# A change to a kernel

A Trainium2 kernel in raw Bass. Each change is traced through the code before it is run; then its result is given, and at the end why.

## The kernel

This version passes the check below.

~~~python
import concourse.bass as bass
from concourse import mybir
from contextlib import ExitStack
P = 128
QUAD = 32
def dlrm_tower_kernel(nc, dense, ids, tables, W1, b1, W2, b2, W3, y):
    fp32, fp32r, fp16, i32 = mybir.dt.float32, mybir.dt.float32r, mybir.dt.float16, mybir.dt.int32
    ALU = mybir.AluOpType
    ACT = mybir.ActivationFunctionType
    B, D = dense.shape
    F = len(tables)
    N = F + 1
    H1, H2 = W2.shape
    TILES = B // P
    PAIRS = TILES // 2
    PAIR_ROWS = N * (N - 1) // 2
    LANES = P // QUAD
    MQ = -(-(N - 1) // LANES)
    Z = MQ + 1
    UNITS = 4
    UG = P // LANES // UNITS
    BANK = 512
    HC1, HC2 = H1 // P, H2 // P
    LOOKUP = (13, 16, 19, 4, 11)
    GROUPS = ((0, 1, 2, 3), (5, 6, 7, 8), (20, 21, 22, 23), (9, 10, 14, 17), (12, 15, 18), (24, 25, 26))
    NG, GROUP, NL = len(GROUPS), len(GROUPS[0]), len(LOOKUP)
    assert sorted(LOOKUP + sum(GROUPS, ())) == list(range(N)) and GROUPS[0][0] == 0
    ROWS = tables[LOOKUP[0] - 1].shape[0]
    assert all(tables[n - 1].shape[0] == ROWS for n in LOOKUP)
    LC = -(-ROWS // P)
    LP = ROWS // LC
    assert LP * LC == ROWS
    JOBS = [(0, 1), (2,), (3,), (4,)]
    JOB_OF = {x: g for g, job in enumerate(JOBS) for x in job}
    SLOT = {x: job.index(x) for job in JOBS for x in job}
    assert sorted(JOB_OF) == list(range(NL))
    NJ = len(JOBS)
    NEXT = 38
    SHARE = 12
    OHB = 4
    def runs(features):
        out, a = [], 0
        while a < len(features):
            e = a + 1
            step = features[e] - features[a] if e < len(features) else 1
            while e < len(features) and step > 0 and features[e] - features[e - 1] == step:
                e += 1
            out.append((a, features[a], features[e - 1] + 1, step if e > a + 1 else 1, e - a))
            a = e
        return out
    def columns(q):
        return min(MQ, N - 1 - MQ * q)
    def pair_row(n, m):
        return D + n * (2 * N - n - 1) // 2 + (m - n - 1)
    pair_runs = []
    for n in range(N - 1):
        for q in range(LANES):
            lo = max(0, n - MQ * q)
            if pair_runs and lo == 0 and columns(q) == MQ and pair_runs[-1][:3] == (n, 0, MQ):
                last = pair_runs[-1]
                pair_runs[-1] = (n, 0, MQ, last[3], last[4] + 1)
            elif lo < columns(q):
                pair_runs.append((n, lo, columns(q), q, 1))
    def uses_of(jobs):
        first = [("T", 0, k) for k in range(NG)]
        second = [("T", 1, k) for k in range(NG)]
        if not jobs:
            return first + second
        return first + [("J", 0)] + second + [("J", g) for g in range(1, NJ)]
    PRO = [("J", g) for g in range(NJ)]
    STEADY = len(uses_of(True))
    assert len(PRO) % 2 == 0 and STEADY % 2 == 0
    ctx = ExitStack()
    with ctx:
        def sb(name, shape, dt=fp32):
            return ctx.enter_context(nc.sbuf_tensor(name, shape, dt))
        def pb(name, shape):
            return ctx.enter_context(nc.psum_tensor(name, shape, fp32))
        def sem(name):
            return ctx.enter_context(nc.semaphore(name))
        ident = sb("ident", [P, P])
        ident16 = sb("ident16", [P, P], fp16)
        w_dense = sb("w_dense", [D, H1])
        w_dense2 = sb("w_dense2", [D, H1])
        w1_h = sb("w1_h", [P, Z, H1])
        w1_l = sb("w1_l", [P, Z, H1])
        w2_sb = sb("w2_sb", [P, HC1, H2])
        w3_sb = sb("w3_sb", [P, HC2])
        b1_sb = sb("b1_sb", [P, HC1])
        b2_sb = sb("b2_sb", [P, HC2])
        early = sb("early", [P, 3 * LC * D])
        stage = early[0:LP, :].rearrange("p (x c) -> p x c", x=3)
        tab_h = sb("tab_h", [LP, NL, LC, D])
        tab_l = sb("tab_l", [LP, NL, LC, D])
        row_i = sb("row_i", [LP, LC], i32)
        row = sb("row", [LP, LC])
        ids_all = sb("ids_all", [P, TILES, F], i32)
        ids16 = sb("ids16", [P, NL, TILES], fp16)
        onehot = sb("onehot", [LP, OHB, LC, 2 * P])
        stash = sb("stash", [D, NL, 2 * P])
        idx = sb("idx", [P, 2, F], i32)
        emb = sb("emb", [P, 2, NG, GROUP, D])
        featT = sb("featT", [D, 2, P, QUAD])
        z_raw = early[:, 0:Z * 2 * P].rearrange("p (z s) -> p z s", z=Z)
        z_h = sb("z_h", [P, Z, 2 * P])
        z_l = sb("z_l", [P, Z, 2 * P])
        h1 = early[:, Z * 2 * P:(Z + HC1) * 2 * P].rearrange("p (c s) -> p c s", c=HC1)
        h2 = sb("h2", [P, HC2, 2 * P])
        w_pair = featT[:, 1].rearrange("p s f -> p (s f)")[:, 0:MQ * H1].rearrange("p (m h) -> p m h", m=MQ)
        y_sb = sb("y_sb", [P, TILES])
        ps_t = pb("ps_t", [P, 2, BANK])
        ps_g = pb("ps_g", [P, 2, UG, P])
        ps_m = pb("ps_m", [P, BANK])
        ps_id = pb("ps_id", [P, 2, 2 * P])
        s_wd, s_wp, s_w2, s_ids = sem("s_wd"), sem("s_wp"), sem("s_w2"), sem("s_ids")
        s_stage = [sem(f"s_stage{x}") for x in range(3)]
        s_gather = [[sem(f"s_gather{b}_{k}") for k in range(NG)] for b in range(2)]
        s_idx = [sem(f"s_idx{b}") for b in range(2)]
        s_dense = [sem(f"s_dense{b}") for b in range(2)]
        s_open = sem("s_open")
        s_gathered = sem("s_gathered")
        s_out = sem("s_out")
        s_zero, s_zero_feat, s_ident0, s_ident, s_ident16, s_row0, s_row, s_ids16, s_wsum = (
            sem(n) for n in ("s_zero", "s_zero_feat", "s_ident0", "s_ident", "s_ident16", "s_row0", "s_row",
                             "s_ids16", "s_wsum"))
        s_w1_h, s_w1_l, s_zero_z = sem("s_w1_h"), sem("s_w1_l"), sem("s_zero_z")
        s_tab_h, s_tab_l = sem("s_tab_h"), sem("s_tab_l")
        s_tr, s_gram, s_p1, s_p2, s_py = (sem(n) for n in ("s_tr", "s_gram", "s_p1", "s_p2", "s_py"))
        s_id, s_looked = sem("s_id"), sem("s_looked")
        s_use_v, s_use_a, s_dt = sem("s_use_v"), sem("s_use_a"), sem("s_dt")
        s_onehot, s_placed = sem("s_onehot"), sem("s_placed")
        s_gram_v, s_gram_a = sem("s_gram_v"), sem("s_gram_a")
        s_z_h, s_z_l = sem("s_z_h"), sem("s_z_l")
        s_h1, s_h2, s_y = sem("s_h1"), sem("s_h2"), sem("s_y")
        block = ctx.enter_context(nc.Block())
        dense_t = dense.rearrange("(p t) d -> t p d", t=TILES)
        ids_t = ids.rearrange("(p t) f -> t p f", t=TILES)
        def unit_move(b, u, j, q):
            c = columns(q)
            m0 = (N - 1) * j + MQ * q
            s0 = b * P + u * UG * LANES + j
            return (z_raw[QUAD * q:QUAD * (q + 1), 0:c, s0:s0 + LANES * (UG - 1) + 1:LANES]
                    .rearrange("p m g -> p g m"),
                    ps_g[QUAD * j:QUAD * (j + 1), u % 2, :, m0:m0 + c])
        def group_moves(bank, b, k):
            return [(featT[:, b, :, f0:end:step].rearrange("p s f -> p f s"),
                     ps_t[:, bank, a * P:(a + n) * P].rearrange("p (f s) -> p f s", s=P))
                    for a, f0, end, step, n in runs(GROUPS[k])]
        def stash_moves(b):
            return [(featT[:, b, :, f0:end:step].rearrange("p s f -> p f s"),
                     stash[:, a:a + n, b * P:(b + 1) * P])
                    for a, f0, end, step, n in runs(LOOKUP)]
        def job_move(bank, g):
            n = len(JOBS[g])
            return (stash[:, JOBS[g][0]:JOBS[g][0] + n, :].rearrange("p x s -> p (x s)"),
                    ps_t[:, bank, 0:n * 2 * P])
        def all_pairs(eng, pair):
            pair(0, True, True)
            with eng.Fori(1, PAIRS - 1) as i:
                pair(i, False, True)
            pair(PAIRS - 1, False, False)
        def place(use, i, jobs):
            p = uses_of(jobs).index(use)
            return p % 2, len(PRO) // 2 + STEADY // 2 * i + p // 2
        def gathers(k):
            return sum(n > 0 for n in GROUPS[k])
        def transposed(i, b, k):
            return (2 * i + b) * NG + k + 1
        def looked_up(g, r):
            return NL * r + JOBS[g][-1] + 1
        def out1(i, c):
            half, slot = divmod(c, HC1 // 2)
            bank = ps_t[:, half, :] if final(i) else ps_m
            return bank[:, slot * 2 * P:(slot + 1) * 2 * P]
        def out2(i, c):
            if final(i) and c:
                return ps_g[:, 0, 0:2, :].rearrange("p a s -> p (a s)")
            return ps_m[:, c * 2 * P:(c + 1) * 2 * P]
        def final(i):
            return isinstance(i, int) and i == PAIRS - 1
        def z_raw_free(eng, i, b):
            if isinstance(i, int) and i == 0:
                eng.wait_ge(s_tab_h, NL)
                eng.wait_ge(s_tab_l, NL)
            else:
                eng.wait_ge(s_z_h, 2 * i + b - 1)
                eng.wait_ge(s_z_l, 2 * i + b - 1)
        @block.sync
        def _(sp):
            def load_idx(i, b):
                if not isinstance(i, int) or i:
                    for k in range(NG):
                        sp.wait_ge(s_gather[b][k], 16 * gathers(k) * i)
                        sp.sem_inc(s_gathered, 1)
                sp.dma_start(idx[:, b, :], ids_t[2 * i + b]).then_inc(s_idx[b], 16)
            def load_dense(i, b):
                if not isinstance(i, int) or i:
                    sp.wait_ge(s_tr, transposed(i - 1, b, NG - 1))
                sp.dma_start(emb[:, b, 0, 0, :], dense_t[2 * i + b]).then_inc(s_dense[b], 16)
            def load_table(x):
                if x >= 3:
                    sp.wait_ge(s_tab_h, x - 2)
                    sp.wait_ge(s_tab_l, x - 2)
                sp.dma_start(stage[:, x % 3, :],
                             tables[LOOKUP[x] - 1].rearrange("(p c) d -> p (c d)", c=LC)).then_inc(s_stage[x % 3], 16)
            load_idx(0, 0)
            load_dense(0, 0)
            sp.dma_start(ids_all[:], ids.rearrange("(p t) f -> p t f", t=TILES)).then_inc(s_ids, 16)
            load_table(0)
            load_table(1)
            load_idx(0, 1)
            load_dense(0, 1)
            load_table(2)
            sp.dma_start(w_dense[:], W1[0:D, :]).then_inc(s_wd, 16)
            sp.dma_start(w_dense2[:], W1[D + PAIR_ROWS:D + PAIR_ROWS + D, :]).then_inc(s_wd, 16)
            sp.wait_ge(s_zero, 1)
            for z, (n, lo, hi, q, count) in enumerate(pair_runs):
                if z and z % SHARE == 0 and 2 + z // SHARE < NL:
                    load_table(2 + z // SHARE)
                if z == NEXT:
                    load_idx(1, 0)
                r = pair_row(n, 1 + MQ * q + lo)
                part = QUAD * q + n
                sp.dma_start(w_pair[part:part + QUAD * (count - 1) + 1:QUAD, lo:hi, :],
                             W1[r:r + (hi - lo) * count, :].rearrange("(a r) h -> a r h", a=count)
                             ).then_inc(s_wp, 16)
            sp.dma_start(w2_sb[:], W2.rearrange("(c p) n -> p c n", p=P)).then_inc(s_w2, 16)
            with nc.allow_non_contiguous_dma(reason="bias and last-layer vectors, 4 bytes a partition"):
                sp.dma_start(b1_sb[:], b1.rearrange("(c p) -> p c", p=P)).then_inc(s_w2, 16)
                sp.dma_start(b2_sb[:], b2.rearrange("(c p) -> p c", p=P)).then_inc(s_w2, 16)
                sp.dma_start(w3_sb[:], W3.rearrange("(c p) o -> p (c o)", p=P)).then_inc(s_w2, 16)
            load_dense(1, 0)
            with sp.Fori(1, PAIRS - 1) as i:
                load_idx(i, 1)
                load_dense(i, 1)
                load_idx(i + 1, 0)
                load_dense(i + 1, 0)
            load_idx(PAIRS - 1, 1)
            load_dense(PAIRS - 1, 1)
            sp.wait_ge(s_y, PAIRS)
            sp.dma_start(y.rearrange("(p t) o -> p (t o)", t=TILES), y_sb[:]).then_inc(s_out, 16)
            sp.wait_ge(s_out, 16)
        @block.gpsimd
        def _(pool):
            pool.memset(ident[:], 0.0).then_inc(s_ident0, 1)
            pool.wait_ge(s_ident0, 1)
            pool.affine_select(out=ident[:], in_=ident[:], compare_op=ALU.not_equal, fill=1.0, base=0,
                               pattern=[[-1, P]], channel_multiplier=1).then_inc(s_ident, 1)
            pool.iota(row_i[:], pattern=[[1, LC]], base=0, channel_multiplier=LC).then_inc(s_row0, 1)
            pool.memset(w_pair[:], 0.0).then_inc(s_zero, 1)
            def tile(i, b):
                if not isinstance(i, int) or i:
                    pool.wait_ge(s_tr, transposed(i - 1, b, NG - 1))
                pool.wait_ge(s_idx[b], 16 * (i + 1))
                pool.sem_inc(s_open, 1)
                for k in range(NG):
                    for x, n in enumerate(GROUPS[k]):
                        if n:
                            pool.indirect_dma_start(
                                emb[:, b, k, x, :], None, tables[n - 1][:, :],
                                bass.IndirectOffsetOnAxis(ap=idx[:, b, n - 1:n], axis=0),
                            ).then_inc(s_gather[b][k], 16)
            for b in range(2):
                tile(0, b)
            with pool.Fori(1, PAIRS) as i:
                for b in range(2):
                    tile(i, b)
        @block.vector
        def _(dve):
            nc.vector.memset(featT[:, 0, :, N:QUAD], 0.0).then_inc(s_zero_feat, 1)
            dve.wait_ge(s_row0, 1)
            nc.vector.tensor_copy(row[:], row_i[:]).then_inc(s_row, 1)
            dve.wait_ge(s_ident, 1)
            nc.vector.tensor_copy(ident16[:], ident[:]).then_inc(s_ident16, 1)
            dve.wait_ge(s_ids, 16)
            for x, n in enumerate(LOOKUP):
                nc.vector.tensor_copy(ids16[:, x, :], ids_all[:, :, n - 1]).then_inc(s_ids16, 1)
            dve.wait_ge(s_row, 1)
            def one_hots(x, r):
                dve.wait_ge(s_id, NJ * r + JOB_OF[x] + 1)
                before = NL * r + x - OHB + 1 if x >= OHB else NL * (r - 1) + (x + OHB if x + OHB < NL else x) + 1
                if x >= OHB or not (isinstance(r, int) and r == 0):
                    dve.wait_ge(s_looked, before)
                for c in range(LC):
                    last = nc.vector.tensor_scalar(onehot[:, x % OHB, c, :].bitcast(fp32r), ps_id[0:LP, SLOT[x], :],
                                                   row[:, c:c + 1], None, ALU.is_equal)
                last.then_inc(s_onehot, 1)
            def evacuate(use, i, jobs):
                bank, _ = place(use, i, jobs)
                if bank:
                    return
                if use[0] == "J":
                    dve.wait_ge(s_looked, looked_up(use[1], i + 1))
                    dve.wait_ge(s_placed, 2 * (i + 1))
                    nc.vector.tensor_copy(*job_move(0, use[1])).then_inc(s_use_v, 1)
                    return
                _, b, k = use
                dve.wait_ge(s_tr, transposed(i, b, k))
                if k == 0:
                    z_raw_free(dve, i, b)
                    nc.vector.tensor_copy(z_raw[:, MQ, b * P:(b + 1) * P], ps_t[:, 0, 0:P]).then_inc(s_dt, 1)
                for move in group_moves(0, b, k):
                    last = nc.vector.tensor_copy(*move)
                last.then_inc(s_use_v, 1)
            def gram(i, b, units):
                t = 2 * i + b
                if units[0] == 0:
                    z_raw_free(dve, i, b)
                for u in units:
                    dve.wait_ge(s_gram, t * UNITS + u + 1)
                    for j in (0, 1):
                        for q in range(LANES):
                            last = nc.vector.tensor_copy(*unit_move(b, u, j, q))
                    last.then_inc(s_gram_v, 1)
            def split(i, b):
                cols = slice(b * P, (b + 1) * P)
                dve.wait_ge(s_z_h, 2 * i + b + 1)
                nc.vector.tensor_tensor(z_l[:, :, cols].bitcast(fp32r), z_raw[:, :, cols], z_h[:, :, cols],
                                        ALU.subtract).then_inc(s_z_l, 1)
            for g in range(NJ):
                for x in JOBS[g]:
                    one_hots(x, 0)
                for x in JOBS[g]:
                    dve.wait_ge(s_stage[x % 3], 16 * (x // 3 + 1))
                    dve.wait_ge(s_tab_h, x + 1)
                    nc.vector.tensor_tensor(tab_l[:, x].rearrange("p c d -> p (c d)").bitcast(fp32r), stage[:, x % 3, :],
                                            tab_h[:, x].rearrange("p c d -> p (c d)"), ALU.subtract).then_inc(s_tab_l, 1)
                if g % 2:
                    dve.wait_ge(s_looked, looked_up(g - 1, 0))
                    nc.vector.tensor_copy(*job_move(0, g - 1)).then_inc(s_use_v, 1)
            dve.wait_ge(s_tab_l, NL)
            for mm in range(MQ):
                for q in range(LANES):
                    if mm == columns(q):
                        nc.vector.memset(z_raw[QUAD * q:QUAD * (q + 1), mm:MQ, :], 0.0).then_inc(s_zero_z, 1)
            dve.wait_ge(s_wd, 32)
            nc.vector.tensor_tensor(w_dense[:], w_dense[:], w_dense2[:], ALU.add).then_inc(s_wsum, 1)
            def split_weights():
                dve.wait_ge(s_wsum, 1)
                dve.wait_ge(s_w1_h, 2)
                nc.vector.tensor_tensor(w1_l[:, MQ, :].bitcast(fp32r), w_dense[:], w1_h[:, MQ, :], ALU.subtract)
                nc.vector.tensor_tensor(w1_l[:, 0:MQ, :].bitcast(fp32r), w_pair, w1_h[:, 0:MQ, :],
                                        ALU.subtract).then_inc(s_w1_l, 1)
                dve.wait_ge(s_w1_l, 1)
                nc.vector.memset(featT[:, 1, :, N:QUAD], 0.0).then_inc(s_zero_feat, 1)
            def pair(i, first, jobs):
                evacuate(("T", 0, 0), i, jobs)
                evacuate(("T", 0, 1), i, jobs)
                if jobs:
                    one_hots(JOBS[0][0], i + 1)
                evacuate(("T", 0, 2), i, jobs)
                evacuate(("T", 0, 3), i, jobs)
                if jobs:
                    one_hots(JOBS[0][1], i + 1)
                evacuate(("T", 0, 4), i, jobs)
                evacuate(("T", 0, 5), i, jobs)
                if jobs:
                    one_hots(JOBS[1][0], i + 1)
                    if first:
                        split_weights()
                    evacuate(("J", 0), i, jobs)
                    if not first:
                        one_hots(JOBS[2][0], i + 1)
                gram(i, 0, range(UNITS))
                if first:
                    one_hots(JOBS[2][0], i + 1)
                for k in range(NG):
                    evacuate(("T", 1, k), i, jobs)
                if jobs:
                    evacuate(("J", 1), i, jobs)
                    one_hots(JOBS[3][0], i + 1)
                split(i, 0)
                gram(i, 1, range(UNITS))
                if jobs:
                    evacuate(("J", 2), i, jobs)
                split(i, 1)
            all_pairs(dve, pair)
        @block.scalar
        def _(act):
            for x in range(NL):
                act.wait_ge(s_stage[x % 3], 16 * (x // 3 + 1))
                nc.scalar.copy(tab_h[:, x].rearrange("p c d -> p (c d)").bitcast(fp32r),
                               stage[:, x % 3, :]).then_inc(s_tab_h, 1)
                if x == JOBS[2][-1]:
                    act.wait_ge(s_looked, looked_up(1, 0))
                    nc.scalar.copy(*job_move(1, 1)).then_inc(s_use_a, 1)
            act.wait_ge(s_looked, looked_up(3, 0))
            nc.scalar.copy(*job_move(1, 3)).then_inc(s_use_a, 1)
            def evacuate(use, i, jobs):
                bank, _ = place(use, i, jobs)
                if not bank:
                    return
                if use[0] == "J":
                    act.wait_ge(s_looked, looked_up(use[1], i + 1))
                    act.wait_ge(s_placed, 2 * (i + 1))
                    nc.scalar.copy(*job_move(1, use[1])).then_inc(s_use_a, 1)
                    return
                _, b, k = use
                act.wait_ge(s_tr, transposed(i, b, k))
                if k == 0:
                    z_raw_free(act, i, b)
                    nc.scalar.copy(z_raw[:, MQ, b * P:(b + 1) * P], ps_t[:, 1, 0:P]).then_inc(s_dt, 1)
                for move in group_moves(1, b, k):
                    last = nc.scalar.copy(*move)
                last.then_inc(s_use_a, 1)
            def gram(i, b, units):
                t = 2 * i + b
                if units[0] == 0:
                    z_raw_free(act, i, b)
                for u in units:
                    act.wait_ge(s_gram, t * UNITS + u + 1)
                    for j in (2, 3):
                        for q in range(LANES):
                            last = nc.scalar.copy(*unit_move(b, u, j, q))
                    last.then_inc(s_gram_a, 1)
            def move_stash(b):
                for move in stash_moves(b):
                    last = nc.scalar.copy(*move)
                last.then_inc(s_placed, 1)
            def split_weights():
                act.wait_ge(s_wsum, 1)
                nc.scalar.copy(w1_h[:, MQ, :].bitcast(fp32r), w_dense[:]).then_inc(s_w1_h, 1)
                act.wait_ge(s_wp, 16 * len(pair_runs))
                nc.scalar.copy(w1_h[:, 0:MQ, :].bitcast(fp32r), w_pair).then_inc(s_w1_h, 1)
                act.wait_ge(s_w1_l, 1)
                move_stash(1)
            def split(i, b):
                t = 2 * i + b
                cols = slice(b * P, (b + 1) * P)
                if isinstance(i, int) and i == 0:
                    act.wait_ge(s_zero_z, 1)
                else:
                    act.wait_ge(s_p1, 2 * i)
                act.wait_ge(s_dt, t + 1)
                act.wait_ge(s_gram_v, (t + 1) * UNITS)
                act.wait_ge(s_gram_a, (t + 1) * UNITS)
                nc.scalar.copy(z_h[:, :, cols].bitcast(fp32r), z_raw[:, :, cols]).then_inc(s_z_h, 1)
            def relu1(i, half):
                act.wait_ge(s_p1, 2 * i + half + 1)
                for c in range(HC1 // 2):
                    c1 = HC1 // 2 * half + c
                    last = nc.scalar.activation(h1[:, c1, :], out1(i, c1), ACT.Relu,
                                                bias=b1_sb[:, c1:c1 + 1])
                last.then_inc(s_h1, 1)
            def relu2(i):
                act.wait_ge(s_p2, i + 1)
                for c in range(HC2):
                    last = nc.scalar.activation(h2[:, c, :], out2(i, c), ACT.Relu,
                                                bias=b2_sb[:, c:c + 1])
                last.then_inc(s_h2, 1)
            def take_y(i):
                act.wait_ge(s_py, i + 1)
                nc.scalar.copy(y_sb[:, bass.ds(2 * i, 2)], ps_m[:, 0:2]).then_inc(s_y, 1)
            def pair(i, first, jobs):
                act.wait_ge(s_use_v, len(PRO) // 2 + STEADY // 2 * i)
                act.wait_ge(s_use_a, len(PRO) // 2 + STEADY // 2 * i)
                if not first:
                    act.wait_ge(s_gram, 2 * i * UNITS)
                evacuate(("T", 0, 0), i, jobs)
                evacuate(("T", 0, 1), i, jobs)
                move_stash(0)
                if not first:
                    move_stash(1)
                for k in range(2, NG - 1):
                    evacuate(("T", 0, k), i, jobs)
                if not first:
                    relu1(i - 1, 0)
                evacuate(("T", 0, NG - 1), i, jobs)
                if first:
                    split_weights()
                if not first:
                    relu1(i - 1, 1)
                gram(i, 0, range(UNITS))
                for k in range(NG):
                    evacuate(("T", 1, k), i, jobs)
                split(i, 0)
                if not first and jobs:
                    relu2(i - 1)
                if jobs:
                    evacuate(("J", 1), i, jobs)
                if first:
                    act.wait_ge(s_w2, 64)
                elif jobs:
                    take_y(i - 1)
                gram(i, 1, range(UNITS))
                split(i, 1)
                if jobs:
                    evacuate(("J", 3), i, jobs)
                else:
                    relu2(i - 1)
                    take_y(i - 1)
            all_pairs(act, pair)
            for half in range(2):
                relu1(PAIRS - 1, half)
            relu2(PAIRS - 1)
            take_y(PAIRS - 1)
        @block.tensor
        def _(pe):
            pe.wait_ge(s_ident16, 1)
            pe.wait_ge(s_ids16, NL)
            def spread_ids(g, r):
                if g >= 1 or not (isinstance(r, int) and r == 0):
                    pe.wait_ge(s_onehot, NL * r + JOBS[g][0])
                for x in JOBS[g]:
                    for b in range(2):
                        last = nc.tensor.matmul(ps_id[:, SLOT[x], b * P:(b + 1) * P],
                                                ids16[:, x, bass.ds(2 * r + b, 1)].to_broadcast([P, P]),
                                                ident16[:], start=True, stop=True)
                last.then_inc(s_id, 1)
            def lookup(g, r, bank, freed, some=(0, 1)):
                if some[0] == 0 and not (isinstance(freed, int) and freed == 0):
                    pe.wait_ge(s_use_a if bank else s_use_v, freed)
                for x in JOBS[g][some[0]:some[-1] + 1]:
                    if isinstance(r, int) and r == 0:
                        pe.wait_ge(s_tab_h, x + 1)
                        pe.wait_ge(s_tab_l, x + 1)
                    pe.wait_ge(s_onehot, NL * r + x + 1)
                    out = ps_t[:, bank, SLOT[x] * 2 * P:(SLOT[x] + 1) * 2 * P]
                    for c in range(LC):
                        for part in (tab_h, tab_l):
                            last = nc.tensor.matmul(out, part[:, x, c, :].bitcast(fp32r),
                                                    onehot[:, x % OHB, c, :].bitcast(fp32r),
                                                    start=(c == 0 and part is tab_h),
                                                    stop=(c == LC - 1 and part is tab_l))
                    last.then_inc(s_looked, 1)
            def job(g, i, some=(0, 1)):
                bank, freed = place(("J", g), i, True)
                lookup(g, i + 1, bank, freed, some)
            def transposes(i, b, jobs, groups):
                for k in groups:
                    bank, freed = place(("T", b, k), i, jobs)
                    pe.wait_ge(s_use_a if bank else s_use_v, freed)
                    if k == 0:
                        pe.wait_ge(s_dense[b], 16 * (i + 1))
                    pe.wait_ge(s_gather[b][k], 16 * gathers(k) * (i + 1))
                    for x in range(len(GROUPS[k])):
                        last = nc.tensor.transpose(ps_t[:, bank, x * P:(x + 1) * P], emb[:, b, k, x, :], ident[:])
                    last.then_inc(s_tr, 1)
            def gram(i, b, units, jobs):
                t = 2 * i + b
                if units[0] == 0:
                    for k in (NG - 2, NG - 1):
                        bank, freed = place(("T", b, k), i, jobs)
                        pe.wait_ge(s_use_a if bank else s_use_v, freed + 1)
                    pe.wait_ge(s_placed, t + 1)
                    if isinstance(t, int) and t < 2:
                        pe.wait_ge(s_zero_feat, t + 1)
                for u in units:
                    if not isinstance(t, int) or t * UNITS + u >= 2:
                        pe.wait_ge(s_gram_v, t * UNITS + u - 1)
                        pe.wait_ge(s_gram_a, t * UNITS + u - 1)
                    for g in range(UG):
                        s0 = (u * UG + g) * LANES
                        last = nc.tensor.matmul(ps_g[:, u % 2, g, 0:LANES * (N - 1)],
                                                featT[:, b, s0:s0 + LANES, :],
                                                featT[:, b, s0:s0 + LANES, 1:N], start=True, stop=True)
                    last.then_inc(s_gram, 1)
            def layer1(i, c):
                half, slot = divmod(c, HC1 // 2)
                if slot == 0:
                    if final(i):
                        pe.wait_ge(s_use_v, len(PRO) // 2 + (STEADY * (PAIRS - 1) + 2 * NG) // 2)
                        pe.wait_ge(s_use_a, len(PRO) // 2 + (STEADY * (PAIRS - 1) + 2 * NG) // 2)
                    elif half:
                        pe.wait_ge(s_h1, 2 * i + 1)
                    elif not isinstance(i, int) or i:
                        pe.wait_ge(s_y, i)
                if c == 0:
                    pe.wait_ge(s_z_h, 2 * i + 2)
                cols = slice(c * P, (c + 1) * P)
                products = [(w, z_h, zz) for zz in range(Z) for w in (w1_h, w1_l)] + [(w1_h, z_l, zz) for zz in range(Z)]
                for k, (w, z, zz) in enumerate(products):
                    if c == 0 and k == 2 * Z:
                        pe.wait_ge(s_z_l, 2 * i + 2)
                    last = nc.tensor.matmul(out1(i, c), w[:, zz, cols].bitcast(fp32r),
                                            z[:, zz, :].bitcast(fp32r), start=(k == 0), stop=(k == len(products) - 1))
                if slot == HC1 // 2 - 1:
                    last.then_inc(s_p1, 1)
            def layer2(i, c2, some=range(HC1)):
                if c2 == 0 and not final(i):
                    pe.wait_ge(s_h1, 2 * i + 2)
                for c in some:
                    last = nc.tensor.matmul(out2(i, c2), w2_sb[:, c, c2 * P:(c2 + 1) * P],
                                            h1[:, c, :], start=(c == 0), stop=(c == HC1 - 1))
                if c2 == HC2 - 1 and some[-1] == HC1 - 1:
                    last.then_inc(s_p2, 1)
            def layer3(i):
                pe.wait_ge(s_h2, i + 1)
                for b in range(2):
                    for c2 in range(HC2):
                        last = nc.tensor.matmul(ps_m[:, b:b + 1], h2[:, c2, b * P:(b + 1) * P], w3_sb[:, c2:c2 + 1],
                                                start=(c2 == 0), stop=(c2 == HC2 - 1))
                last.then_inc(s_py, 1)
            spread_ids(0, 0)
            for g in range(NJ):
                if g + 1 < NJ:
                    spread_ids(g + 1, 0)
                lookup(g, 0, g % 2, g // 2)
            def pair(i, first, jobs):
                if jobs:
                    spread_ids(0, i + 1)
                transposes(i, 0, jobs, (0, 1))
                if not first:
                    layer1(i - 1, 0)
                transposes(i, 0, jobs, (2, 3))
                if not first:
                    layer1(i - 1, 1)
                transposes(i, 0, jobs, range(4, NG))
                if not first:
                    layer1(i - 1, 2)
                if jobs:
                    spread_ids(1, i + 1)
                    job(0, i)
                    if not first:
                        spread_ids(2, i + 1)
                if not first:
                    layer1(i - 1, 3)
                gram(i, 0, range(UNITS), jobs)
                if jobs:
                    spread_ids(2 if first else 3, i + 1)
                transposes(i, 1, jobs, (0, 1))
                if not first:
                    layer2(i - 1, 0)
                transposes(i, 1, jobs, (2, 3))
                if not first and jobs:
                    layer2(i - 1, 1, range(HC1 // 2))
                transposes(i, 1, jobs, range(4, NG))
                if not first and jobs:
                    layer2(i - 1, 1, range(HC1 // 2, HC1))
                if jobs:
                    job(1, i)
                    if first:
                        spread_ids(3, i + 1)
                if not first and jobs:
                    layer3(i - 1)
                gram(i, 1, range(UNITS), jobs)
                if jobs:
                    job(2, i)
                    job(3, i)
                if first:
                    pe.wait_ge(s_w1_h, 2)
                    pe.wait_ge(s_w1_l, 1)
                    pe.wait_ge(s_w2, 64)
            all_pairs(pe, pair)
            layer2(PAIRS - 2, 1)
            layer1(PAIRS - 1, 0)
            layer3(PAIRS - 2)
            for c in range(1, HC1):
                layer1(PAIRS - 1, c)
            pe.wait_ge(s_y, PAIRS - 1)
            pe.wait_ge(s_gram_v, TILES * UNITS)
            pe.wait_ge(s_gram_a, TILES * UNITS)
            for c in range(HC1):
                if c % (HC1 // 2) == 0:
                    pe.wait_ge(s_h1, 2 * (PAIRS - 1) + c // (HC1 // 2) + 1)
                for c2 in range(HC2):
                    layer2(PAIRS - 1, c2, (c,))
            layer3(PAIRS - 1)
_F = 26
_INS = (['r_dense_features', 'ids'] + [f'tbl_{f}' for f in range(_F)]
        + ['W_top1', 'b_top1', 'W_top2', 'b_top2', 'W_top3'])
def kernel(**inputs):
    import numpy as _np
    import concourse.bacc as _bacc
    from concourse import mybir as _mybir
    from concourse.bass_utils import run_bass_kernel_spmd as _run
    nc = _bacc.Bacc("TRN2", target_bir_lowering=False, num_devices=1)
    arrays, args = {}, []
    for name in _INS:
        a = _np.ascontiguousarray(inputs[name])
        arrays[f"in_{name}_dram"] = a
        args.append(nc.dram_tensor(f"in_{name}_dram", a.shape, _mybir.dt.from_np(a.dtype), kind="ExternalInput").ap())
    batch = inputs['r_dense_features'].shape[0]
    out = nc.dram_tensor("out_0_dram", (batch, 1), _mybir.dt.float32, kind="ExternalOutput").ap()
    dlrm_tower_kernel(nc, args[0], args[1], args[2:2 + _F], *args[2 + _F:], out)
    r = _run(nc, [arrays], core_ids=[0])
    return r.results[0]["out_0_dram"]
~~~

## The check

Each version is built for the chip and then run in the instruction-level simulator with its race detector on. The run must end, and the outputs must be finite and agree with the reference within bounds. A version can fail by a data race, a semaphore race, a deadlock, NaN or inf, wrong values, a read of memory that it has not written, or a refusal by the build. The simulator fills memory that was never written with NaN and refuses most reads of bytes that still belong to an earlier tile.

## Change 1, to the kernel above

~~~diff
--- before.py
+++ after.py
@@ -38,6 +38,8 @@
     NEXT = 38
     SHARE = 12
     OHB = 4
+    BY_DVE, BY_ACT, BUFFER0 = (0, 2, 4), (1, 3), (0, 1, 2, 3, 2)
+    assert sorted(BY_DVE + BY_ACT) == list(range(NL)) and len(BY_DVE) == 3 and len(BY_ACT) == 2
     def runs(features):
         out, a = [], 0
         while a < len(features):
@@ -94,6 +96,7 @@
         tab_l = sb("tab_l", [LP, NL, LC, D])
         row_i = sb("row_i", [LP, LC], i32)
         row = sb("row", [LP, LC])
+        minus_row = sb("minus_row", [LP, LC])
         ids_all = sb("ids_all", [P, TILES, F], i32)
         ids16 = sb("ids16", [P, NL, TILES], fp16)
         onehot = sb("onehot", [LP, OHB, LC, 2 * P])
@@ -127,8 +130,11 @@
         s_tab_h, s_tab_l = sem("s_tab_h"), sem("s_tab_l")
         s_tr, s_gram, s_p1, s_p2, s_py = (sem(n) for n in ("s_tr", "s_gram", "s_p1", "s_p2", "s_py"))
         s_id, s_looked = sem("s_id"), sem("s_looked")
+        s_id0_v, s_id0_a = sem("s_id0_v"), sem("s_id0_a")
         s_use_v, s_use_a, s_dt = sem("s_use_v"), sem("s_use_a"), sem("s_dt")
         s_onehot, s_placed = sem("s_onehot"), sem("s_placed")
+        s_onehot0_v, s_onehot0_a, s_distance = sem("s_onehot0_v"), sem("s_onehot0_a"), sem("s_distance")
+        s_minus_row = sem("s_minus_row")
         s_gram_v, s_gram_a = sem("s_gram_v"), sem("s_gram_a")
         s_z_h, s_z_l = sem("s_z_h"), sem("s_z_l")
         s_h1, s_h2, s_y = sem("s_h1"), sem("s_h2"), sem("s_y")
@@ -176,6 +182,13 @@
             if final(i) and c:
                 return ps_g[:, 0, 0:2, :].rearrange("p a s -> p (a s)")
             return ps_m[:, c * 2 * P:(c + 1) * 2 * P]
+        def ids0(x):
+            if x == BY_DVE[2]:
+                return ps_g[:, 0, 0:2, :].rearrange("p a s -> p (a s)")
+            if x in BY_DVE:
+                return ps_id[:, BY_DVE.index(x), :]
+            slot = BY_ACT.index(x)
+            return ps_m[:, slot * 2 * P:(slot + 1) * 2 * P]
         def final(i):
             return isinstance(i, int) and i == PAIRS - 1
         def z_raw_free(eng, i, b):
@@ -276,15 +289,32 @@
             for x, n in enumerate(LOOKUP):
                 nc.vector.tensor_copy(ids16[:, x, :], ids_all[:, :, n - 1]).then_inc(s_ids16, 1)
             dve.wait_ge(s_row, 1)
+            nc.vector.tensor_scalar(minus_row[:], row[:], -1.0, None, ALU.mult).then_inc(s_minus_row, 1)
+            def equal(x, buffer, numbers):
+                for c in range(LC):
+                    last = nc.vector.tensor_scalar(onehot[:, buffer, c, :].bitcast(fp32r), numbers,
+                                                   row[:, c:c + 1], None, ALU.is_equal)
+                return last
+            def one_hots0(x):
+                dve.wait_ge(s_id0_v, 1)
+                if BUFFER0.index(BUFFER0[x]) != x:
+                    dve.wait_ge(s_looked, BUFFER0.index(BUFFER0[x]) + 1)
+                equal(x, BUFFER0[x], ids0(x)[0:LP]).then_inc(s_onehot0_v, 1)
+            def table_rest(x):
+                dve.wait_ge(s_tab_h, x + 1)
+                nc.vector.tensor_tensor(tab_l[:, x].rearrange("p c d -> p (c d)").bitcast(fp32r), stage[:, x % 3, :],
+                                        tab_h[:, x].rearrange("p c d -> p (c d)"), ALU.subtract).then_inc(s_tab_l, 1)
+            def evacuate0(g):
+                dve.wait_ge(s_looked, looked_up(g, 0))
+                nc.vector.tensor_copy(*job_move(0, g)).then_inc(s_use_v, 1)
             def one_hots(x, r):
-                dve.wait_ge(s_id, NJ * r + JOB_OF[x] + 1)
-                before = NL * r + x - OHB + 1 if x >= OHB else NL * (r - 1) + (x + OHB if x + OHB < NL else x) + 1
-                if x >= OHB or not (isinstance(r, int) and r == 0):
-                    dve.wait_ge(s_looked, before)
-                for c in range(LC):
-                    last = nc.vector.tensor_scalar(onehot[:, x % OHB, c, :].bitcast(fp32r), ps_id[0:LP, SLOT[x], :],
-                                                   row[:, c:c + 1], None, ALU.is_equal)
-                last.then_inc(s_onehot, 1)
+                dve.wait_ge(s_id, NJ * (r - 1) + JOB_OF[x] + 1)
+                if isinstance(r, int) and r == 1 and x < OHB:
+                    dve.wait_ge(s_looked, max(y for y in range(NL) if BUFFER0[y] == x) + 1)
+                else:
+                    dve.wait_ge(s_looked, NL * r + x - OHB + 1 if x >= OHB else
+                                NL * (r - 1) + (x + OHB if x + OHB < NL else x) + 1)
+                equal(x, x % OHB, ps_id[0:LP, SLOT[x], :]).then_inc(s_onehot, 1)
             def evacuate(use, i, jobs):
                 bank, _ = place(use, i, jobs)
                 if bank:
@@ -317,17 +347,19 @@
                 dve.wait_ge(s_z_h, 2 * i + b + 1)
                 nc.vector.tensor_tensor(z_l[:, :, cols].bitcast(fp32r), z_raw[:, :, cols], z_h[:, :, cols],
                                         ALU.subtract).then_inc(s_z_l, 1)
-            for g in range(NJ):
-                for x in JOBS[g]:
-                    one_hots(x, 0)
-                for x in JOBS[g]:
-                    dve.wait_ge(s_stage[x % 3], 16 * (x // 3 + 1))
-                    dve.wait_ge(s_tab_h, x + 1)
-                    nc.vector.tensor_tensor(tab_l[:, x].rearrange("p c d -> p (c d)").bitcast(fp32r), stage[:, x % 3, :],
-                                            tab_h[:, x].rearrange("p c d -> p (c d)"), ALU.subtract).then_inc(s_tab_l, 1)
-                if g % 2:
-                    dve.wait_ge(s_looked, looked_up(g - 1, 0))
-                    nc.vector.tensor_copy(*job_move(0, g - 1)).then_inc(s_use_v, 1)
+            one_hots0(0)
+            table_rest(0)
+            table_rest(1)
+            one_hots0(2)
+            table_rest(2)
+            evacuate0(0)
+            table_rest(3)
+            table_rest(4)
+            one_hots0(4)
+            for x in JOBS[0]:
+                one_hots(x, 1)
+                if x == JOBS[0][0]:
+                    evacuate0(2)
             dve.wait_ge(s_tab_l, NL)
             for mm in range(MQ):
                 for q in range(LANES):
@@ -346,23 +378,23 @@
             def pair(i, first, jobs):
                 evacuate(("T", 0, 0), i, jobs)
                 evacuate(("T", 0, 1), i, jobs)
-                if jobs:
+                if jobs and not first:
                     one_hots(JOBS[0][0], i + 1)
                 evacuate(("T", 0, 2), i, jobs)
                 evacuate(("T", 0, 3), i, jobs)
-                if jobs:
+                if jobs and not first:
                     one_hots(JOBS[0][1], i + 1)
                 evacuate(("T", 0, 4), i, jobs)
                 evacuate(("T", 0, 5), i, jobs)
                 if jobs:
                     one_hots(JOBS[1][0], i + 1)
-                    if first:
-                        split_weights()
-                    evacuate(("J", 0), i, jobs)
                     if not first:
+                        evacuate(("J", 0), i, jobs)
                         one_hots(JOBS[2][0], i + 1)
                 gram(i, 0, range(UNITS))
                 if first:
+                    split_weights()
+                    evacuate(("J", 0), i, jobs)
                     one_hots(JOBS[2][0], i + 1)
                 for k in range(NG):
                     evacuate(("T", 1, k), i, jobs)
@@ -377,15 +409,32 @@
             all_pairs(dve, pair)
         @block.scalar
         def _(act):
-            for x in range(NL):
+            def round_table(x):
                 act.wait_ge(s_stage[x % 3], 16 * (x // 3 + 1))
                 nc.scalar.copy(tab_h[:, x].rearrange("p c d -> p (c d)").bitcast(fp32r),
                                stage[:, x % 3, :]).then_inc(s_tab_h, 1)
-                if x == JOBS[2][-1]:
-                    act.wait_ge(s_looked, looked_up(1, 0))
-                    nc.scalar.copy(*job_move(1, 1)).then_inc(s_use_a, 1)
-            act.wait_ge(s_looked, looked_up(3, 0))
-            nc.scalar.copy(*job_move(1, 3)).then_inc(s_use_a, 1)
+            def one_hots0(x):
+                turn = BY_ACT.index(x)
+                act.wait_ge(s_id0_a, 1)
+                act.wait_ge(s_minus_row, 1)
+                for c in range(LC):
+                    last = nc.scalar.activation(onehot[:, BUFFER0[x], c, :].bitcast(fp32r), ids0(x)[0:LP], ACT.Abs,
+                                                bias=minus_row[:, c:c + 1])
+                last.then_inc(s_distance, 1)
+                act.wait_ge(s_distance, turn + 1)
+                whole = onehot[:, BUFFER0[x]].rearrange("p c s -> p (c s)")
+                nc.scalar.activation(whole.bitcast(fp32r), whole, ACT.Relu, bias=1.0, scale=-1.0).then_inc(s_onehot0_a, 1)
+            def evacuate0(g):
+                act.wait_ge(s_looked, looked_up(g, 0))
+                nc.scalar.copy(*job_move(1, g)).then_inc(s_use_a, 1)
+            for x in range(3):
+                round_table(x)
+            one_hots0(1)
+            for x in range(3, NL):
+                round_table(x)
+            one_hots0(3)
+            evacuate0(1)
+            evacuate0(3)
             def evacuate(use, i, jobs):
                 bank, _ = place(use, i, jobs)
                 if not bank:
@@ -466,11 +515,11 @@
                 if not first:
                     relu1(i - 1, 0)
                 evacuate(("T", 0, NG - 1), i, jobs)
+                if not first:
+                    relu1(i - 1, 1)
+                gram(i, 0, range(UNITS))
                 if first:
                     split_weights()
-                if not first:
-                    relu1(i - 1, 1)
-                gram(i, 0, range(UNITS))
                 for k in range(NG):
                     evacuate(("T", 1, k), i, jobs)
                 split(i, 0)
@@ -499,14 +548,22 @@
             pe.wait_ge(s_ident16, 1)
             pe.wait_ge(s_ids16, NL)
             def spread_ids(g, r):
-                if g >= 1 or not (isinstance(r, int) and r == 0):
-                    pe.wait_ge(s_onehot, NL * r + JOBS[g][0])
+                if g == 0 and isinstance(r, int) and r == 1:
+                    pe.wait_ge(s_onehot0_v, len(BY_DVE))
+                else:
+                    pe.wait_ge(s_onehot, NL * (r - 1) + JOBS[g][0])
                 for x in JOBS[g]:
                     for b in range(2):
                         last = nc.tensor.matmul(ps_id[:, SLOT[x], b * P:(b + 1) * P],
                                                 ids16[:, x, bass.ds(2 * r + b, 1)].to_broadcast([P, P]),
                                                 ident16[:], start=True, stop=True)
                 last.then_inc(s_id, 1)
+            def spread_ids0(lookups, done):
+                for x in lookups:
+                    for b in range(2):
+                        last = nc.tensor.matmul(ids0(x)[:, b * P:(b + 1) * P], ids16[:, x, b:b + 1].to_broadcast([P, P]),
+                                                ident16[:], start=True, stop=True)
+                last.then_inc(done, 1)
             def lookup(g, r, bank, freed, some=(0, 1)):
                 if some[0] == 0 and not (isinstance(freed, int) and freed == 0):
                     pe.wait_ge(s_use_a if bank else s_use_v, freed)
@@ -514,12 +571,19 @@
                     if isinstance(r, int) and r == 0:
                         pe.wait_ge(s_tab_h, x + 1)
                         pe.wait_ge(s_tab_l, x + 1)
-                    pe.wait_ge(s_onehot, NL * r + x + 1)
+                        if x in BY_DVE:
+                            pe.wait_ge(s_onehot0_v, BY_DVE.index(x) + 1)
+                        else:
+                            pe.wait_ge(s_onehot0_a, BY_ACT.index(x) + 1)
+                        buffer = BUFFER0[x]
+                    else:
+                        pe.wait_ge(s_onehot, NL * (r - 1) + x + 1)
+                        buffer = x % OHB
                     out = ps_t[:, bank, SLOT[x] * 2 * P:(SLOT[x] + 1) * 2 * P]
                     for c in range(LC):
                         for part in (tab_h, tab_l):
                             last = nc.tensor.matmul(out, part[:, x, c, :].bitcast(fp32r),
-                                                    onehot[:, x % OHB, c, :].bitcast(fp32r),
+                                                    onehot[:, buffer, c, :].bitcast(fp32r),
                                                     start=(c == 0 and part is tab_h),
                                                     stop=(c == LC - 1 and part is tab_l))
                     last.then_inc(s_looked, 1)
@@ -591,10 +655,9 @@
                         last = nc.tensor.matmul(ps_m[:, b:b + 1], h2[:, c2, b * P:(b + 1) * P], w3_sb[:, c2:c2 + 1],
                                                 start=(c2 == 0), stop=(c2 == HC2 - 1))
                 last.then_inc(s_py, 1)
-            spread_ids(0, 0)
+            spread_ids0(BY_DVE, s_id0_v)
+            spread_ids0(BY_ACT, s_id0_a)
             for g in range(NJ):
-                if g + 1 < NJ:
-                    spread_ids(g + 1, 0)
                 lookup(g, 0, g % 2, g // 2)
             def pair(i, first, jobs):
                 if jobs:
~~~

### Trace

1. Hunks in order.
 - Constants `BY_DVE=(0,2,4)`, `BY_ACT=(1,3)`, `BUFFER0=(0,1,2,3,2)`.
 - New SBUF `minus_row` [LP, LC].
 - New semaphores `s_id0_v/a`, `s_onehot0_v/a`, `s_distance`, `s_minus_row`.
 - `ids0(x)`: lookup 0→`ps_id[:,0]`, 2→`ps_id[:,1]`, 4→`ps_g[:,0,0:2]`, 1 and 3→halves of `ps_m`.
 - Vector: `minus_row`, `equal`, `one_hots0`, `table_rest`, `evacuate0`, rebased `one_hots`, new prologue, reordered `pair(0)`.
 - Scalar: `round_table`, `one_hots0` through Abs and Relu, new order; `split_weights` moved behind `gram(0,0)`.
 - Tensor: `spread_ids` rebased, `spread_ids0`, `lookup` waits, prologue.

2. Banks. `ps_id` is [128,2,256] fp32, 2 KiB, one bank; `ps_m` is one bank. `ps_g` is [128,2,UG=8,128], 8 KiB, four banks; `ps_g[:,0,0:2]` is 256 columns in its first bank. `ps_t` takes two. The total stays 8. New SBUF is LC*4 bytes a partition, small.

3. PE prologue: ten matmuls, then `lookup`. `spread_ids0(BY_DVE)` writes `ps_id` and `ps_g` and increments `s_id0_v` on the last; the Trainium skill says matmuls complete in program order, so 1 covers all six. `s_id0_a` covers the four into `ps_m`. Each matmul is start and stop alone, so several groups in one bank do not accumulate across. The DVE reads `ps_id`/`ps_g` while PE writes `ps_m`: different banks.

4. Prologue lookups. g=0: x=0 waits `s_onehot0_v>=1`, x=1 waits `s_onehot0_a>=1`, x=2 `s_onehot0_v>=2`, x=3 `s_onehot0_a>=2`, x=4 `s_onehot0_v>=3`. Banks 0,1,0,1 with freed 0,0,1,1. Job 2 needs `s_use_v>=1`, job 3 `s_use_a>=1`.

5. Is there a cycle? DVE order: one_hots0(0), rest 0,1, one_hots0(2), rest 2, evacuate0(0) waiting `s_looked>=2`, rest 3,4, one_hots0(4) waiting `s_looked>=BUFFER0.index(2)+1=3`. ACT order: tables 0,1,2, one_hots0(1), tables 3,4, one_hots0(3), evacuate0(1) waiting `s_looked>=looked_up(1,0)=3`, evacuate0(3) waiting 5.
 PE: x=0,1 need tab_l 0,1 and onehot 0,1, none blocked; `s_looked`=2. DVE evacuates job 0, `s_use_v`=1. PE job 1 (x=2), bank 1, looked=3. ACT must first finish tables 3 and 4 and one_hots0(3); neither waits on looked. evacuate0(1) then gives `s_use_a`=1. PE job 2 (x=3): `s_use_v>=1`, tab_l 3, onehot0_a 2; looked=4. Job 3 (x=4): `s_use_a>=1`, onehot0_v>=3; DVE one_hots0(4) needs looked 3. Looked=5. No cycle here.

6. Table loads on SP. Loads 3 and 4 are issued inside the pair_runs loop at z=12 and 24, with `load_table(3)` waiting `s_tab_h>=1`, `s_tab_l>=1`, and 4 waiting 2 and 2. `sp.wait_ge(s_zero,1)` comes from Pool, whose `memset(w_pair)` has no wait of its own. rest(0), rest(1) themselves wait only on ACT tables, behind one_hots0(0). The DVE wait on `s_stage` is dropped in `table_rest`; ACT's `s_tab_h>=x+1` is incremented after ACT's stage wait and read, so the ordering passes through `s_tab_h`. That is transitive for data landing.

7. DVE then runs `one_hots(0,1)`: waits `s_id >= NJ*0+0+1=1`, and `s_looked >= max(y with BUFFER0[y]==0)+1=1`. `s_id`=1 comes from `spread_ids(0,1)`, first in PE `pair(0)`, after all prologue lookups: it waits `s_onehot0_v>=3`, met. For x=4's lookup nothing waits on DVE beyond one_hots0(4), which precedes. PE's `spread_ids(0,1)` overwrites `ps_id` both slots; DVE read them in one_hots0(0) and (2), covered by 3. Good. `evacuate0(2)` falls between the two `one_hots`: PE before `s_id`=1 needs job 2 and job 3, none of which needs `s_use_v`=2. Transposes of pair 0 come after `spread_ids(0,1)`: `place(("T",0,0),0,True)`=(0,2), needing `s_use_v>=2`, which follows `one_hots(0,1)`. No cycle.
 `one_hots(1,1)`: `s_looked >= 2`, s_id 1; buffer 1 held x=1. Good.

8. Counts of `s_onehot`, now only from r>=1: x=0→1, 1→2, so `NL*(r-1)+x+1`. `spread_ids(1,1)` waits `s_onehot>=JOBS[1][0]=2`; g=2 waits 3; g=3 waits 4; `spread_ids(0,2)` waits 5. `s_id` for r=1: 1..4, matching `NJ*(r-1)+JOB_OF+1`. In the Fori r=i+1 gives `NL*i+...`, valid.

9. `one_hots(2,1)`, buffer 2: max y with BUFFER0==2 is 4, so `s_looked>=5`; x=3 waits 4. x=4, r=1: `NL+4-4+1=6`, meaning lookup x=0 of round 1, buffer 0. Fine. r=2, x=0: `5+4+1=10`, x=4 of r=1 in buffer 0; x=1: `NL+1+1=7`. Fine.

10. First pair on DVE: evacuates T0 k even banks, `one_hots(2,1)` with `s_id>=2`. PE: `spread_ids(1,1)` after transposes(0..5) waits `s_onehot>=2`, already met; then `job(0,0)`: `place(("J",0))` p=6, bank 0, freed `2+3=5`. `s_use_v`: prologue 2, then T0 k=0,2,4 gives 5. Needs `s_onehot>=1,2`. Then PE `gram(0,0)`: `k=4`: p=4, bank 0, freed 4, +1=5; `k=5`: p=5, bank 1, freed 4, +1=5; `s_placed>=1`; `s_zero_feat>=1`.

11. DVE `gram(0,0)` now precedes `split_weights` and `evacuate(J,0)`. PE's gram units need `s_gram_v`, `s_gram_a` of earlier units only. ACT does `gram(0,0)` before `split_weights`. After gram, PE does `spread_ids(2,1)`: `s_onehot>=3`, which `one_hots(2,1)` gave before gram. Then transposes(0,1,(0,1)): ("T",1,0) is p=7, bank 1, freed 2+3=5, met by ACT's T0 k=1,3,5. ("T",1,1) is p=8, bank 0, freed `2+4=6`: needs `evacuate(J,0)`, which waits `s_looked>=7` and `s_placed>=2(i+1)=2`.

12. Does `s_placed>=2` arrive? ACT `move_stash(1)` in `split_weights` waits `s_w1_l>=1`; DVE's `split_weights` waits `s_wsum`, `s_w1_h>=2`; ACT gives the second `s_w1_h` after `s_wp`. DVE split follows its gram(0,0), ACT's follows its own gram(0,0). `s_wp` needs SP's pair loads: at z=38 SP's `load_idx(1,0)` waits gathers of tile 0 only. No dependence on later compute. `load_dense(1,0)` comes after. No cycle.

13. `w_pair` aliases `featT[:,1]`. Writers of `featT[:,1]` once `w_pair` is loaded are T1 moves, stash and DVE's memset of `featT[:, 1, :, N:QUAD]`: ACT's T1 moves follow its `split_weights`, which waits `s_w1_l>=1`; DVE's memset and T1 moves follow its own split and wait. PE's `gram(0,1)` waits `s_zero_feat>=2` and placed 2. `z_raw` aliases `early` with `stage`: `z_raw_free` for i=0 b=0 waits tab_h, tab_l 5. Does `gram(0,1)`'s `z_raw_free` wait `s_z_h>=0`? Value 2*0+b only uses `i==0`; fine. `h1` in `early` is written in pair 1.

14. Moved ACT `split_weights` reads `w_pair`, `w_dense`; `s_wsum` comes from DVE before `pair`. No conflict with gram 0, which reads `featT[:,0]` only.

15. Does the first `ps_g` gram matmul overwrite x=4's ids before read? Bank 0 of `ps_g`, u=0 with no `s_gram_v` wait. DVE's read ended at `s_onehot0_v`=3, on which PE waited in `lookup(3)`. Closed. `ps_m`: ACT's Abs reads end before `s_onehot0_a`=2, waited on by PE; first later write is `layer1(0,0)` in pair 1.

16. Abs result: `|id - row|`, then `relu(1 - d)`, exact for integers; ids exact in fp16 if below 2048, and the one-hot path already compares them so. An id of the round-1 path is the same data. `s_distance` waits 1 then 2, so the in-place Relu reads landed data. Its `bias=1.0` is a float while other calls give `b1_sb` pointers. The Trainium skill says scale and bias may be immediates. The builder's handling of a float bias is not shown. Input `whole` is fp32 written through an fp32r view, legal width, and values are small integers. The output is an fp32r bitcast, so the matmul sees rounded producers.

17. `minus_row` DVE write follows `s_row>=1`; ACT waits `s_minus_row`. `BUFFER0` reuse: buffer 2 for x=4 waits looked 3. ACT buffers 1 and 3 are fresh. All LC blocks are written. Does Abs need stale `onehot`? No.

18. Bank conflicts: DVE reads `ps_id` (0) while PE may write `ps_id` no more, having signalled all. ACT reads `ps_m` only, DVE `ps_id`/`ps_g`. ACT evacuate0(1) of bank 1 while PE writes bank 0; job 3 waits `s_use_a`. ACT evacuate0(3) late: PE T0 k=1 is p=1, bank 1, freed 2, waits `s_use_a>=2`. Closed.

19. Stash hazard: `evacuate0` writes all of `stash` in round 0. ACT `pair(0)` waits `s_use_v>=2` and `s_use_a>=2` before `move_stash(0)`. DVE `evacuate0(2)` precedes. Job 0 of round 1 rewrites `stash` after `s_placed>=2`. Closed.

20. Tail of pair 0: `evacuate(J,1)` p=13, bank 1, ACT; DVE skips it and does `one_hots(4,1)`: `s_id>=4` from PE `spread_ids(3,1)` after `job(1,0)`, needing `s_onehot>=4`, from `one_hots(3,1)` with `s_id>=3`. `job(1)` needs `s_use_a` freed 2+6=8: prologue 2, T0 three, T1 k=0,2,4 three. All produced earlier.

21. Every suspicion closes. The riskiest new access is the reuse of `ps_g` bank 0 and `ps_m` for ids, closed by `pe.wait_ge(s_onehot0_v, BY_DVE.index(x) + 1)` and its ACT twin. The residue is the float bias of the Relu. A pass is forecast.

Verdict before the run: it passes the check (chance of passing: 83 in 100).

### Result

The version passed the check.

## Why change 1 passed

A near version failed with a data race:

~~~text
PsumBankConflict: PSUM bank conflict (core 0): PE WRITE(ps_id) and the earlier DVE READ(ps_id) both use PSUM bank 7, partitions 0-31, and nothing orders them: the earlier instruction is DVE instruction #27 and engine PE is only synchronized with DVE instructions through #17.
[cut]
~~~

From that version to this one:

~~~diff
--- before.py
+++ after.py
@@ -184,6 +184,8 @@
             return ps_m[:, c * 2 * P:(c + 1) * 2 * P]
         def ids0(x):
+            if x == BY_DVE[2]:
+                return ps_g[:, 0, 0:2, :].rearrange("p a s -> p (a s)")
             if x in BY_DVE:
-                return ps_id[:, BY_DVE.index(x) % 2, :]
+                return ps_id[:, BY_DVE.index(x), :]
             slot = BY_ACT.index(x)
             return ps_m[:, slot * 2 * P:(slot + 1) * 2 * P]
@@ -295,5 +297,5 @@
                 return last
             def one_hots0(x):
-                dve.wait_ge(s_id0_v, 1 + (BY_DVE.index(x) > 1))
+                dve.wait_ge(s_id0_v, 1)
                 if BUFFER0.index(BUFFER0[x]) != x:
                     dve.wait_ge(s_looked, BUFFER0.index(BUFFER0[x]) + 1)
@@ -654,8 +656,6 @@
                                                 start=(c2 == 0), stop=(c2 == HC2 - 1))
                 last.then_inc(s_py, 1)
-            spread_ids0(BY_DVE[:2], s_id0_v)
+            spread_ids0(BY_DVE, s_id0_v)
             spread_ids0(BY_ACT, s_id0_a)
-            pe.wait_ge(s_onehot0_v, 1)
-            spread_ids0(BY_DVE[2:], s_id0_v)
             for g in range(NJ):
                 lookup(g, 0, g % 2, g // 2)
~~~

The easiest place to break is `ps_id`. Both its slots, `[P, 2, 2 * P]` in fp32, fill one PSUM bank, and round 0 has three lookups for the Vector engine.

In the near version `ids0(4)` was slot `BY_DVE.index(x) % 2`, which is 0. PE wrote it after `pe.wait_ge(s_onehot0_v, 1)`. That wait covers only `one_hots0(0)`. `one_hots0(2)` reads slot 1 and could still be running: other columns, same bank. The message names PE WRITE(ps_id) against DVE READ(ps_id) in bank 7, with PE synchronized only through DVE #17 while the read is #27. The likely pair is the id matmuls of lookup 4 and an `equal` of lookup 2.

Now `if x == BY_DVE[2]` sends lookup 4 to `ps_g[:, 0, 0:2, :]`, another bank, and `spread_ids0(BY_DVE, s_id0_v)` issues all six matmuls before the one increment that DVE awaits. PE next writes `ps_id` in `spread_ids(0, 1)`, behind `pe.wait_ge(s_onehot0_v, len(BY_DVE))`, that is 3. `gram(0, 0)` reuses that `ps_g` bank after `lookup` for x = 4 has also waited for 3.

The deciding rule, from the Trainium skill's PSUM page and the message: accesses by two engines must be ordered per bank and 32-partition quadrant, not per column.

On a chip. No chip run of this version is shown, and a pass in the simulator leaves that open.

The trace in hindsight. The forecast was right. Steps 3, 7, 15 and 18 decided it: six matmuls before `s_id0_v`, the wait for 3 before `ps_id` is rewritten, the same wait before the gram matmuls enter `ps_g`, and "PE may write `ps_id` no more". The recount agrees: 8 banks, the `s_looked` thresholds 2, 3 and 5 of step 5 (`evacuate0(2)` adds a wait for 4), freed values 5, 5, 6 and 8.



Step 16 rested on two open points: the builder's handling of `bias=1.0`, and ids small enough for fp16, since the table size is not printed. The pass settles both for this check's inputs.

To carry over. When ids or other matmul results are moved into a PSUM tensor that another engine is still reading, check that the writer waits for every read of that bank in the same quadrant, not only for the read of the columns it overwrites.
